# A change to a kernel

A Trainium2 kernel in Tile for eight cores. Each change is traced through the code before it is run; then its result is given, and at the end why.

## The inputs

From the reference program:

~~~python
kernel_name = 'mk_flamingo_gated_d1_seqx_r2_7198af'
~~~

The reference program's inputs, by name, type and shape, before any split over the cores:

~~~text
x: bfloat16 [8, 512, 512]
ctx_1024: bfloat16 [8, 512, 512]
g_xattn: bfloat16 [1]
g_ffn: bfloat16 [1]
L0_xattn_Wq: bfloat16 [512, 512]
L0_xattn_bq: bfloat16 [512]
L0_xattn_Wk: bfloat16 [512, 512]
L0_xattn_bk: bfloat16 [512]
L0_xattn_Wv: bfloat16 [512, 512]
L0_xattn_bv: bfloat16 [512]
L0_xattn_Wo: bfloat16 [512, 512]
L0_xattn_bo: bfloat16 [512]
L0_xattn_w1: bfloat16 [64, 3]
L0_xattn_b1: bfloat16 [64]
L0_xattn_w2: bfloat16 [64, 64]
L0_xattn_b2: bfloat16 [64]
L0_xattn_w3: bfloat16 [1, 64]
L0_xattn_b3: bfloat16 [1]
L0_ffn_w1: bfloat16 [2048, 512]
L0_ffn_w2: bfloat16 [512, 2048]
~~~

## The kernel

This version passes the check below.

~~~python
import math
import concourse.bass as bass
import concourse.tile as tile
from concourse import mybir
from concourse.masks import make_identity
BF = mybir.dt.bfloat16
F32 = mybir.dt.float32
U16 = mybir.dt.uint16
ALU = mybir.AluOpType
ACTF = mybir.ActivationFunctionType
AX = mybir.AxisListType
MAGIC = 12582912.0
EPS = 1e-5
LOG_T_MIN = math.log(0.1)
LOG_T_MAX = math.log(10.0)
def input_shard_spec():
    ax = ("core_a", "core_b", "hbm")
    return {"x": (ax, None, None), "ctx_1024": (ax, None, None)}
def kernel(tc, ins, outs):
    nc = tc.nc
    out = outs[0]
    V, A, G, T = nc.vector, nc.scalar, nc.gpsimd, nc.tensor
    ET = mybir.EngineType
    with (
        tc.sbuf_pool(name="const", bufs=1) as cp,
        tc.sbuf_pool(name="work", bufs=2) as wp,
        tc.sbuf_pool(name="epool", bufs=5) as ep,
        tc.manual_schedule(engines={ET.PE, ET.Activation, ET.DVE}),
    ):
        pE = tc.sbuf_pool(name="early", bufs=1)
        pe = pE.__enter__()
        x_t = [cp.tile([128, 512], BF, name=f"x{t}") for t in range(4)]
        for t in range(4):
            nc.scalar.dma_start(out=x_t[t][:], in_=ins["x"][0, t * 128:(t + 1) * 128, :])
        bq_b = cp.tile([128, 4], BF, name="bq_b")
        bk_b = cp.tile([128, 4], BF, name="bk_b")
        nc.scalar.dma_start(out=bk_b[:], in_=ins["L0_xattn_bk"][:].rearrange("(t p) -> p t", p=128))
        nc.scalar.dma_start(out=bq_b[:], in_=ins["L0_xattn_bq"][:].rearrange("(t p) -> p t", p=128))
        def tload(name, src, cols, rows, pool=cp):
            t = pool.tile([128, cols // 128, rows], BF, name=name)
            nc.sync.dma_start_transpose(out=t[:], in_=src)
            return t
        ctxT = tload("ctxT", ins["ctx_1024"][0], 512, 512, pe)
        WkT = tload("WkT", ins["L0_xattn_Wk"][:, :], 512, 512, pe)
        WqT = tload("WqT", ins["L0_xattn_Wq"][:, :], 512, 512, pe)
        WvT = tload("WvT", ins["L0_xattn_Wv"][:, :], 512, 512, pe)
        w1T = tload("w1T", ins["L0_ffn_w1"][:, :], 512, 2048)
        w2T = tload("w2T", ins["L0_ffn_w2"][:, :], 2048, 512)
        WoT = tload("WoT", ins["L0_xattn_Wo"][:, :], 512, 512)
        bv_b = cp.tile([128, 512], BF, name="bv_b")
        bo_b = cp.tile([128, 512], BF, name="bo_b")
        mw1_b = cp.tile([128, 64, 3], BF, name="mw1_b")
        mw1r = cp.tile([64, 3], BF, name="mw1r")
        mw2_b = cp.tile([64, 64], BF, name="mw2_b")
        sv_b = cp.tile([64, 4], BF, name="sv_b")
        gs_b = cp.tile([128, 3], BF, name="gs_b")
        D = nc.sync
        D.dma_start(out=bv_b[:], in_=ins["L0_xattn_bv"][:].partition_broadcast(128))
        D.dma_start(out=mw2_b[:], in_=ins["L0_xattn_w2"][:, :])
        D.dma_start(out=mw1_b[:], in_=ins["L0_xattn_w1"][:, :].rearrange("a b -> (a b)").partition_broadcast(128).rearrange("p (a b) -> p a b", b=3))
        D.dma_start(out=mw1r[:], in_=ins["L0_xattn_w1"][:, :])
        D.dma_start(out=sv_b[:, 0:1], in_=ins["L0_xattn_b1"][:].rearrange("(p o) -> p o", o=1))
        D.dma_start(out=sv_b[:, 1:2], in_=ins["L0_xattn_b2"][:].rearrange("(p o) -> p o", o=1))
        D.dma_start(out=sv_b[:, 2:3], in_=ins["L0_xattn_w3"][:, :].rearrange("o p -> p o"))
        for i, n in enumerate(("g_xattn", "g_ffn", "L0_xattn_b3")):
            D.dma_start(out=gs_b[:, i:i + 1], in_=ins[n][:].partition_broadcast(128))
        D.dma_start(out=bo_b[:], in_=ins["L0_xattn_bo"][:].partition_broadcast(128))
        ident = cp.tile([128, 128], BF, name="ident")
        make_identity(nc, ident[:])
        mhalf = cp.tile([128, 4], F32, name="mhalf")
        V.memset(mhalf[:], -0.5)
        ones = cp.tile([128, 128], BF, name="ones")
        V.memset(ones[:], 1.0)
        onesf = cp.tile([128, 128], F32, name="onesf")
        V.memset(onesf[:], 1.0)
        zeros = cp.tile([128, 512], BF, name="zeros")
        V.memset(zeros[:], 0.0)
        mask4 = cp.tile([128, 4], F32, name="mask4")
        V.memset(mask4[:], 0.0)
        for j in range(4):
            V.memset(mask4[32 * j:32 * j + 32, j:j + 1], 1.0)
        lnc = cp.tile([128, 1], F32, name="lnc")
        V.memset(lnc[:], math.log(math.sqrt(32.0) / 2.0))
        QTa = cp.tile([128, 8, 512], BF, name="QTa")
        KTa = cp.tile([128, 8, 512], BF, name="KTa")
        Va = cp.tile([128, 4, 16, 33], BF, name="Va")
        rs32 = 1.0 / math.sqrt(32.0)
        bqs = cp.tile([128, 4], F32, name="bqs")
        bks = cp.tile([128, 4], F32, name="bks")
        def rstd_of(mv, n, name):
            r = wp.tile([128, n], F32, name=name)
            ve = wp.tile([128, n], F32, name=name + "e")
            V.tensor_scalar(ve[:], mv, EPS, None, ALU.add)
            G.tensor_tensor(r[:], ve[:], mhalf[:, 0:n], ALU.pow)
            return r
        st = cp.tile([128, 4, 6], F32, name="st")
        mv = cp.tile([128, 4, 2], F32, name="mv")
        for t in range(4):
            V.bn_stats(st[:, t, :], x_t[t][:])
        for t in range(4):
            V.bn_aggr(mv[:, t, :], st[:, t, :])
        r1 = rstd_of(mv[:, :, 1], 4, "r1")
        V.tensor_copy(bks[:], bk_b[:])
        V.tensor_scalar(bqs[:], bq_b[:], rs32, None, ALU.mult)
        xn = pe.tile([128, 4, 512], BF, name="xn")
        xnT = pe.tile([128, 4, 512], BF, name="xnT")
        for t in range(4):
            V.tensor_scalar(xn[:, t, :], x_t[t][:], mv[:, t, 0:1], r1[:, t:t + 1], ALU.subtract, ALU.mult)
        for b in range(2):
            G.memset(KTa[64 * b + 32:64 * b + 64, :, :], 1.0)
            G.memset(QTa[64 * b + 32:64 * b + 64, :, :], 0.0)
        G.memset(Va[:, :, :, 32:33], 1.0)
        QT = cp.tile([128, 4, 512], BF, name="QT")
        KT = cp.tile([128, 4, 512], BF, name="KT")
        SQ = cp.tile([128, 4], F32, name="SQ")
        SK = cp.tile([128, 4], F32, name="SK")
        negm = cp.tile([128, 4, 16], F32, name="negm")
        Z1 = cp.tile([128, 4, 16], F32, name="Z1")
        rZ1 = cp.tile([128, 4, 16], F32, name="rZ1")
        ent = cp.tile([128, 16], F32, name="ent")
        junk = cp.tile([128, 128], F32, name="junk")
        pA = tc.psum_pool(name="psA", bufs=1)
        psA = pA.__enter__()
        def mt(shape, dt, name):
            return psA.tile(shape, dt, name=name, tag="m")
        def proj(W, src, g, name):
            p = mt([128, 512], F32, name)
            for i in range(4):
                T.matmul(p[:], W[:, i, g * 128:(g + 1) * 128], src[:, i, :], start=i == 0, stop=i == 3)
            return p
        def kproj(g):
            p = proj(WkT, ctxT, g, "pk")
            A.activation(KT[:, g, :], p[:], ACTF.Identity, bias=bks[:, g:g + 1], accum_out=SK[:, g:g + 1])
        def qproj(g):
            p = proj(WqT, xnT, g, "pq")
            A.activation(QT[:, g, :], p[:], ACTF.Identity, bias=bqs[:, g:g + 1], scale=rs32, accum_out=SQ[:, g:g + 1])
        def xtr(t):
            pt = psA.tile([128, 4, 128], BF, name="pt", tag="S", bufs=3)
            for i in range(4):
                T.transpose(pt[:, i, :], xn[:, t, i * 128:(i + 1) * 128], ident[:])
            (V.tensor_copy if t % 2 else A.copy)(xnT[:, :, t * 128:(t + 1) * 128], pt[:])
        steps = [(g, qt, u) for g in range(4) for qt in range(4) for u in range(2)]
        St, Et, Pt, Gt = {}, {}, {}, {}
        def p1_S(s):
            g, qt, u = steps[s]
            S = psA.tile([128, 2, 512], F32, name="S", tag="S", bufs=3)
            for jj in range(2):
                j = 2 * u + jj
                T.matmul(S[:, jj, :], QT[32 * j:32 * j + 32, g, qt * 128:(qt + 1) * 128], KT[32 * j:32 * j + 32, g, :], start=True, stop=True)
            St[s] = S
        def p1_max(s):
            g, qt, u = steps[s]
            h0 = 4 * g + 2 * u
            V.tensor_reduce(negm[:, qt, h0:h0 + 2], St[s][:], AX.X, ALU.max, negate=True)
        def p1_exp(s):
            g, qt, u = steps[s]
            h0 = 4 * g + 2 * u
            E = ep.tile([128, 2, 512], BF, name="E", tag="E")
            for jj in range(2):
                A.activation(E[:, jj, :], St[s][:, jj, :], ACTF.Exp, bias=negm[:, qt, h0 + jj:h0 + jj + 1], accum_out=Z1[:, qt, h0 + jj:h0 + jj + 1])
            Et[s] = E
        def p1_P(s):
            g, qt, u = steps[s]
            h0 = 4 * g + 2 * u
            V.reciprocal(rZ1[:, qt, h0:h0 + 2], Z1[:, qt, h0:h0 + 2])
            P = ep.tile([128, 2, 512], BF, name="P")
            for jj in range(2):
                G.tensor_scalar(P[:, jj, :], Et[s][:, jj, :], rZ1[:, qt, h0 + jj:h0 + jj + 1], 0.0, ALU.mult, ALU.add)
            Pt[s] = P
        def p1_gram(s):
            g, qt, u = steps[s]
            if s % 8 == 0:
                Gt[g] = psA.tile([128, 4, 128], F32, name="Gp", tag="g")
                T.matmul(Gt[g][:].rearrange("p a b -> p (a b)"), zeros[:, 0:128], zeros[:], start=True, stop=False, skip_group_check=True)
            for jj in range(2):
                for c in range(4):
                    pc = Pt[s][:, jj, c * 128:(c + 1) * 128]
                    T.matmul(Gt[g][:, 2 * u + jj, :], pc, pc, start=False, stop=(qt == 3 and c == 3), skip_group_check=True)
        def p1_ent(g):
            for j in range(4):
                V.tensor_tensor_reduce(junk[:], Gt[g][:, j, :], ident[:], 1.0, 0.0, ALU.mult, ALU.add, ent[:, 4 * g + j:4 * g + j + 1])
        def vproj(t):
            pv = mt([128, 512], F32, "pv")
            for i in range(4):
                T.matmul(pv[:], ctxT[:, i, t * 128:(t + 1) * 128], WvT[:, i, :], start=i == 0, stop=i == 3)
            V.tensor_tensor(Va[:, t, :, 0:32], pv[:].rearrange("p (h d) -> p h d", d=32), bv_b[:].rearrange("p (h d) -> p h d", d=32), ALU.add)
        w1f = w1T[:].rearrange("p a b -> p (a b)")
        w2f = w2T[:].rearrange("p a b -> p (a b)")
        wsp = {}
        def wabs(n, b):
            wf = (w1f, w2f)[n]
            if (n, b) == (0, 0):
                wsp[0] = mt([128, 2], F32, "wsp")
            absw = wp.tile([128, 2048], BF, name="absw", tag="absw")
            V.tensor_scalar(absw[:].bitcast(U16), wf[:, b * 2048:(b + 1) * 2048].bitcast(U16), 0x7FFF, None, ALU.bitwise_and)
            for i in range(16):
                T.matmul(wsp[0][:, n:n + 1], absw[:, i * 128:(i + 1) * 128], ones[:, 0:1], start=b == 0 and i == 0, stop=b == 3 and i == 15)
        sw = cp.tile([128, 2], F32, name="sw")
        rsw = cp.tile([128, 2], F32, name="rsw")
        swp = cp.tile([128, 2], F32, name="swp")
        sg = cp.tile([128, 2], F32, name="sg")
        tg = cp.tile([128, 2], F32, name="tg")
        gs = cp.tile([128, 3], F32, name="gs")
        def wscale():
            V.tensor_copy(swp[:], wsp[0][:])
            sp = mt([128, 2], F32, "sp")
            T.matmul(sp[:], onesf[:], swp[:], start=True, stop=True)
            V.tensor_scalar(sw[:], sp[:], 1.0 / (2048.0 * 512.0), EPS, ALU.mult, ALU.max)
            V.reciprocal(rsw[:], sw[:])
            V.tensor_scalar(sg[:], sw[:], 1.0 / 127.0, None, ALU.mult)
            V.tensor_scalar(sg[:, 1:2], sg[:, 1:2], tg[:, 1:2], None, ALU.mult)
        def tern(n, c):
            wc = (w1f, w2f)[n][:, c * 2048:(c + 1) * 2048]
            V.tensor_scalar(wc, wc, rsw[:, n:n + 1], 192.0, ALU.mult, ALU.add)
            V.tensor_scalar(wc, wc, 193.0, 191.0, ALU.min, ALU.max)
            if n == 0:
                V.tensor_scalar(wc, wc, 192.0, None, ALU.subtract)
            else:
                G.tensor_scalar(wc, wc, -192.0, 1.0, ALU.add, ALU.mult)
        W1F = cp.tile([128, 3, 64], F32, name="W1F")
        sv = cp.tile([64, 4], F32, name="sv")
        b1p = cp.tile([64, 1], F32, name="b1p")
        w3b = cp.tile([64, 128], F32, name="w3b")
        mw2T = cp.tile([64, 64], F32, name="mw2T")
        def small_prep():
            for f, sc in enumerate((1.0 / (512.0 * 512.0), -1.0 / 512.0, 1.0 / (512.0 * 511.0))):
                V.tensor_scalar(W1F[:, f, :], mw1_b[:, :, f], sc, None, ALU.mult)
            V.tensor_copy(sv[:, 0:3], sv_b[:, 0:3])
            V.tensor_scalar(b1p[:], mw1r[:, 2:3], -1.0 / (512.0 * 511.0), None, ALU.mult)
            V.tensor_tensor(b1p[:], b1p[:], sv[:, 0:1], ALU.add)
            V.tensor_scalar(w3b[:], ones[0:64, :], sv[:, 2:3], None, ALU.mult)
            V.tensor_copy(gs[:], gs_b[:])
            A.activation(tg[:], gs[:, 0:2], ACTF.Tanh)
            w2p = mt([64, 64], BF, "w2p")
            T.transpose(w2p[:], mw2_b[:], ident[0:64, 0:64])
            V.tensor_copy(mw2T[:], w2p[:])
        xb = cp.tile([128, 4, 512], F32, name="xb")
        def xb_prep(t):
            G.tensor_scalar(xb[:, t, :], bo_b[:], tg[:, 0:1], 0.0, ALU.mult, ALU.add)
            G.tensor_tensor(xb[:, t, :], xb[:, t, :], x_t[t][:], ALU.add)
        prod = cp.tile([128, 4], F32, name="prod")
        rm = cp.tile([128, 4, 4], F32, name="rm")
        def mean_feat():
            V.tensor_tensor(prod[:], SQ[:], SK[:], ALU.mult)
            for g in range(4):
                V.tensor_scalar(rm[:, g, :], mask4[:], prod[:, g:g + 1], None, ALU.mult)
        kproj(0)
        kproj(1)
        for t in range(4):
            xtr(t)
        qproj(0)
        p1_S(0)
        p1_max(0)
        kproj(2)
        p1_S(1)
        kproj(3)
        extras = {2: lambda: qproj(1), 5: lambda: qproj(2), 8: lambda: qproj(3),
                  10: small_prep,
                  11: lambda: vproj(0), 12: lambda: vproj(1), 13: lambda: vproj(2), 14: lambda: vproj(3),
                  16: lambda: wabs(0, 0), 17: lambda: wabs(0, 1), 19: lambda: wabs(0, 2), 20: lambda: wabs(0, 3),
                  22: lambda: wabs(1, 0), 23: lambda: wabs(1, 1), 25: lambda: wabs(1, 2), 26: lambda: wabs(1, 3),
                  28: wscale, 29: mean_feat}
        for s in range(32):
            if s + 2 < 32:
                p1_S(s + 2)
            if s + 1 < 32:
                p1_max(s + 1)
            p1_exp(s)
            if s >= 1:
                p1_P(s - 1)
            if s >= 3:
                p1_gram(s - 3)
                if (s - 3) % 8 == 7:
                    p1_ent((s - 3) // 8)
            if s in extras:
                extras[s]()
            if s == 10:
                for j in range(4):
                    dst = slice(64 * (j % 2), 64 * (j % 2) + 32)
                    nc.sync.dma_start(out=KTa[dst, j // 2::2, :], in_=KT[32 * j:32 * j + 32, :, :])
                    nc.sync.dma_start(out=QTa[dst, j // 2::2, :], in_=QT[32 * j:32 * j + 32, :, :])
        nmb = cp.tile([128, 4, 2, 8], BF, name="nmb")
        V.tensor_copy(nmb[:].rearrange("p q b t -> p q t b"), negm[:].rearrange("p q (t b) -> p q t b", b=2))
        mp = mt([16, 512], F32, "mp")
        for qt in range(4):
            T.matmul(mp[:, qt * 128:(qt + 1) * 128], nmb[:, qt, :, :].rearrange("p b t -> p (b t)"), ident[:], start=True, stop=True)
        MT = cp.tile([16, 512], BF, name="MT")
        V.tensor_copy(MT[:], mp[:])
        for b in range(2):
            nc.sync.dma_start(out=QTa[64 * b + 32:64 * b + 33, :, :], in_=MT[8 * b:8 * b + 8, :])
        p1_P(31)
        p1_gram(29)
        h1p = mt([64, 16], F32, "h1p")
        T.matmul(h1p[:], W1F[:, 0, :], rm[:].rearrange("p a b -> p (a b)"), start=True, stop=False)
        for qt in range(4):
            T.matmul(h1p[:], W1F[:, 1, :], negm[:, qt, :], start=False, stop=False)
        p1_gram(30)
        tern(0, 0)
        p1_gram(31)
        p1_ent(3)
        T.matmul(h1p[:], W1F[:, 2, :], ent[:], start=False, stop=True)
        g1 = cp.tile([64, 16], F32, name="g1")
        A.activation(g1[:], h1p[:], ACTF.Gelu, bias=b1p[:])
        tern(0, 1)
        h2p = psA.tile([64, 16], F32, name="h2p", tag="g")
        T.matmul(h2p[:], mw2T[:], g1[:], start=True, stop=True)
        g2 = cp.tile([64, 16], F32, name="g2")
        A.activation(g2[:], h2p[:], ACTF.Gelu, bias=sv[:, 1:2])
        ltp = mt([128, 16], F32, "ltp")
        T.matmul(ltp[:], w3b[:], g2[:], start=True, stop=True)
        lt = cp.tile([128, 16], F32, name="lt")
        V.tensor_scalar(lt[:], ltp[:], gs[:, 2:3], LOG_T_MIN, ALU.add, ALU.max)
        V.tensor_scalar(lt[:], lt[:], LOG_T_MAX, None, ALU.min)
        ct = cp.tile([128, 8], F32, name="ct")
        for b in range(2):
            A.activation(ct[64 * b:64 * b + 64, :], lt[64 * b:64 * b + 64, b::2], ACTF.Exp, bias=lnc[64 * b:64 * b + 64, :], scale=-1.0)
        pA.__exit__(None, None, None)
        pE.__exit__(None, None, None)
        def qscale(t):
            qs = slice(t * 128, t * 128 + 128)
            for p in range(8):
                V.tensor_scalar(QTa[:, p, qs], QTa[:, p, qs], ct[:, p:p + 1], None, ALU.mult)
        pL = tc.sbuf_pool(name="late", bufs=1)
        every = pL.__enter__().tile([128, 4, 8, 512], BF, name="every")
        mine = [cp.tile([128, 512], BF, name=f"mine{t}") for t in range(4)]
        pB = tc.psum_pool(name="psB", bufs=2)
        psB = pB.__enter__()
        S2t, E2t, avt, attn_t, stt = {}, {}, {}, {}, {}
        def p2_S(i):
            t, p = divmod(i, 8)
            qs = slice(t * 128, t * 128 + 128)
            S2 = psB.tile([128, 2, 4, 128], F32, name="S2", tag="S2")
            for c in range(4):
                for b in range(2):
                    r = slice(64 * b, 64 * b + 64)
                    T.matmul(S2[:, b, c, :], KTa[r, p, c * 128:(c + 1) * 128], QTa[r, p, qs], start=True, stop=True)
            S2t[i] = S2
        def p2_exp(i):
            e = ep.tile([128, 2, 4, 128], BF, name="E2", tag="E")
            A.activation(e[:], S2t[i][:], ACTF.Exp)
            E2t[i] = e
        def p2_av(i):
            t, p = divmod(i, 8)
            if p == 0:
                attn_t[t] = wp.tile([128, 16, 32], BF, name="attn")
            if p % 4 == 0:
                avt[0] = psB.tile([128, 8, 33], F32, name="av", tag="av", bufs=2)
            av = avt[0]
            for b in range(2):
                h = 2 * p + b
                for c in range(4):
                    T.matmul(av[:, h % 8, :], E2t[i][:, b, c, :], Va[:, c, h, :], start=c == 0, stop=c == 3)
            if p % 4 == 3:
                half = p // 4
                rz = wp.tile([128, 8], F32, name="rz")
                V.reciprocal(rz[:], av[:, :, 32])
                V.tensor_tensor(attn_t[t][:, 8 * half:8 * half + 8, :], av[:, :, 0:32], rz[:].unsqueeze(2).to_broadcast([128, 8, 32]), ALU.mult)
        def pm(shape, dt, name):
            return psB.tile(shape, dt, name=name, tag="m")
        def tA(t):
            at = attn_t[t][:].rearrange("p h d -> p (h d)")
            pt = pm([128, 4, 128], BF, "pt1")
            for i in range(4):
                T.transpose(pt[:, i, :], at[:, i * 128:(i + 1) * 128], ident[:])
            aT = wp.tile([128, 4, 128], BF, name="aT")
            V.tensor_copy(aT[:], pt[:])
            po = pm([128, 512], F32, "po")
            for g in range(4):
                T.matmul(po[:], aT[:, g, :], WoT[:, g, :], start=g == 0, stop=g == 3)
            x1 = wp.tile([128, 512], F32, name="x1", bufs=3)
            V.scalar_tensor_tensor(x1[:], po[:], tg[:, 0:1], xb[:, t, :], ALU.mult, ALU.add)
            st2 = wp.tile([128, 6], F32, name="st2")
            mv2 = wp.tile([128, 2], F32, name="mv2")
            V.bn_stats(st2[:], x1[:])
            V.bn_aggr(mv2[:], st2[:])
            r2 = rstd_of(mv2[:, 1:2], 1, "r2")
            xc = wp.tile([128, 512], F32, name="xc")
            V.tensor_scalar(xc[:], x1[:], mv2[:, 0:1], None, ALU.subtract)
            am = wp.tile([128, 1], F32, name="am")
            V.tensor_reduce(am[:], xc[:], AX.X, ALU.max, apply_absolute_value=True)
            V.tensor_scalar(am[:], am[:], r2[:], EPS, ALU.mult, ALU.max)
            qs_ = wp.tile([128, 1], F32, name="qs_")
            V.reciprocal(qs_[:], am[:])
            V.tensor_scalar(qs_[:], qs_[:], r2[:], 127.0, ALU.mult, ALU.mult)
            xq = wp.tile([128, 512], BF, name="xq")
            V.tensor_scalar(xc[:], xc[:], qs_[:], MAGIC, ALU.mult, ALU.add)
            V.tensor_scalar(xq[:], xc[:], MAGIC, None, ALU.subtract)
            al = wp.tile([128, 1], F32, name="al")
            V.tensor_scalar(al[:], am[:], sg[:, 0:1], None, ALU.mult)
            stt[t] = dict(x1=x1, xq=xq, al=al)
        def tB0(t):
            d = stt[t]
            pt = pm([128, 4, 128], BF, "pt2")
            for i in range(4):
                T.transpose(pt[:, i, :], d["xq"][:, i * 128:(i + 1) * 128], ident[:])
            d["xqT"] = wp.tile([128, 4, 128], BF, name="xqT")
            V.tensor_copy(d["xqT"][:], pt[:])
            d["H"] = wp.tile([128, 2048], F32, name="H")
            d["hm4"] = wp.tile([128, 4], F32, name="hm4")
        def tB1(t, n):
            d = stt[t]
            ph = pm([128, 512], F32, "ph")
            for i in range(4):
                T.matmul(ph[:], d["xqT"][:, i, :], w1T[:, i, n * 512:(n + 1) * 512], start=i == 0, stop=i == 3)
            hn = d["H"][:, n * 512:(n + 1) * 512]
            A.activation(hn, ph[:], ACTF.Gelu, scale=d["al"][:])
            V.tensor_reduce(d["hm4"][:, n:n + 1], hn, AX.X, ALU.max, apply_absolute_value=True)
        def tC1(t):
            d = stt[t]
            hm = wp.tile([128, 1], F32, name="hm")
            V.tensor_reduce(hm[:], d["hm4"][:], AX.X, ALU.max)
            V.tensor_scalar(hm[:], hm[:], EPS, None, ALU.max)
            hs = wp.tile([128, 1], F32, name="hs")
            V.reciprocal(hs[:], hm[:])
            V.tensor_scalar(hs[:], hs[:], 127.0, None, ALU.mult)
            d["hq"] = wp.tile([128, 2048], BF, name="hq")
            for n in range(4):
                sl = slice(n * 512, (n + 1) * 512)
                V.tensor_scalar(d["H"][:, sl], d["H"][:, sl], hs[:], MAGIC, ALU.mult, ALU.add)
                if n % 2:
                    G.tensor_scalar(d["hq"][:, sl], d["H"][:, sl], -MAGIC, 1.0, ALU.add, ALU.mult)
                else:
                    V.tensor_scalar(d["hq"][:, sl], d["H"][:, sl], MAGIC, None, ALU.subtract)
            d["be"] = wp.tile([128, 1], F32, name="be")
            V.tensor_scalar(d["be"][:], hm[:], sg[:, 1:2], None, ALU.mult)
            d["hqT"] = wp.tile([128, 16, 128], BF, name="hqT")
        def tC2(t, n):
            d = stt[t]
            pt = pm([128, 4, 128], BF, "pt3")
            for i in range(4):
                T.transpose(pt[:, i, :], d["hq"][:, (4 * n + i) * 128:(4 * n + i + 1) * 128], ident[:])
            V.tensor_copy(d["hqT"][:, 4 * n:4 * n + 4, :], pt[:])
        def tC3(t):
            d = stt[t]
            py = pm([128, 512], F32, "py")
            for i in range(16):
                T.matmul(py[:], d["hqT"][:, i, :], w2T[:, i, :], start=i == 0, stop=i == 15)
            V.scalar_tensor_tensor(mine[t][:], py[:], d["be"][:], d["x1"][:], ALU.mult, ALU.add)
        qscale(0)
        for t in range(4):
            xb_prep(t)
        p2_S(0)
        p2_S(1)
        for c in range(2, 4):
            tern(0, c)
        for c in range(4):
            tern(1, c)
        for t in range(1, 4):
            qscale(t)
        with tc.collective(replica_groups=[list(range(8))], shared_outs=[every[:]], sems=4) as cc:
            def send(t):
                cc.remote_dma_broadcast_einops(every[:, t], mine[t][:], remote_sem=cc.sems[t], repeat="R p f -> S p R f")
                cc.wait_inc(cc.sems[t], 16, acquire=[every[:, t]])
                nc.sync.dma_start(out=out[:, t * 128:(t + 1) * 128, :].rearrange("r p f -> p r f"), in_=every[:, t])
            def extra(t, p):
                if p == 0 and t >= 1:
                    tA(t - 1)
                if p == 1 and t >= 2:
                    tC2(t - 2, 0)
                    tC2(t - 2, 1)
                if p == 2 and t >= 2:
                    tC2(t - 2, 2)
                    tC2(t - 2, 3)
                    tC3(t - 2)
                    send(t - 2)
                if p == 4 and t >= 1:
                    tB0(t - 1)
                if p == 5 and t >= 1:
                    for n in range(4):
                        tB1(t - 1, n)
                    tC1(t - 1)
            for i in range(32):
                t, p = divmod(i, 8)
                p2_exp(i)
                p2_av(i)
                if i + 2 < 32:
                    p2_S(i + 2)
                extra(t, p)
            for p in range(8):
                extra(4, p)
            for n in range(4):
                tC2(3, n)
            tC3(3)
            send(3)
        pB.__exit__(None, None, None)
        pL.__exit__(None, None, None)
~~~

## The check

Each version is built for the chip and then run in the instruction-level simulator with its race detector on. The run must end, and the outputs must be finite and agree with the reference within bounds. A version can fail by a data race, a semaphore race, a deadlock, NaN or inf, wrong values, a read of memory that it has not written, or a refusal by the build. The simulator fills memory that was never written with NaN and refuses most reads of bytes that still belong to an earlier tile. Tile gives a tile its slot at its first write; tiles of one tag take their slots in the order in which the code first writes them, while other ready work may be reordered; a deadlock over slots is found when the kernel is built.

## Change 1, to the kernel above

~~~diff
--- before.py
+++ after.py
@@ -25,7 +25,7 @@
         tc.sbuf_pool(name="const", bufs=1) as cp,
         tc.sbuf_pool(name="work", bufs=2) as wp,
         tc.sbuf_pool(name="epool", bufs=5) as ep,
-        tc.manual_schedule(engines={ET.PE, ET.Activation, ET.DVE}),
+        tc.manual_schedule(engines={ET.PE, ET.Activation, ET.DVE, ET.Pool}),
     ):
         pE = tc.sbuf_pool(name="early", bufs=1)
         pe = pE.__enter__()
@@ -87,6 +87,10 @@
         rs32 = 1.0 / math.sqrt(32.0)
         bqs = cp.tile([128, 4], F32, name="bqs")
         bks = cp.tile([128, 4], F32, name="bks")
+        for b in range(2):
+            V.memset(QTa[64 * b + 32:64 * b + 64, :, :], 0.0)
+        warm = cp.tile([128, 1], F32, name="warm")
+        A.activation(warm[:], lnc[:], ACTF.Exp)
         def rstd_of(mv, n, name):
             r = wp.tile([128, n], F32, name=name)
             ve = wp.tile([128, n], F32, name=name + "e")
@@ -107,8 +111,7 @@
         for t in range(4):
             V.tensor_scalar(xn[:, t, :], x_t[t][:], mv[:, t, 0:1], r1[:, t:t + 1], ALU.subtract, ALU.mult)
         for b in range(2):
-            G.memset(KTa[64 * b + 32:64 * b + 64, :, :], 1.0)
-            G.memset(QTa[64 * b + 32:64 * b + 64, :, :], 0.0)
+            G.memset(KTa[64 * b + 32:64 * b + 33, :, :], 1.0)
         G.memset(Va[:, :, :, 32:33], 1.0)
         QT = cp.tile([128, 4, 512], BF, name="QT")
         KT = cp.tile([128, 4, 512], BF, name="KT")
@@ -123,19 +126,19 @@
         psA = pA.__enter__()
         def mt(shape, dt, name):
             return psA.tile(shape, dt, name=name, tag="m")
-        def proj(W, src, g, name):
-            p = mt([128, 512], F32, name)
+        def proj(W, src, g, name, tag="m"):
+            p = psA.tile([128, 512], F32, name=name, tag=tag, bufs=3 if tag == "S" else 1)
             for i in range(4):
                 T.matmul(p[:], W[:, i, g * 128:(g + 1) * 128], src[:, i, :], start=i == 0, stop=i == 3)
             return p
         def kproj(g):
-            p = proj(WkT, ctxT, g, "pk")
+            p = proj(WkT, ctxT, g, "pk", "S")
             A.activation(KT[:, g, :], p[:], ACTF.Identity, bias=bks[:, g:g + 1], accum_out=SK[:, g:g + 1])
         def qproj(g):
-            p = proj(WqT, xnT, g, "pq")
+            p = proj(WqT, xnT, g, "pq", "S" if g == 0 else "m")
             A.activation(QT[:, g, :], p[:], ACTF.Identity, bias=bqs[:, g:g + 1], scale=rs32, accum_out=SQ[:, g:g + 1])
         def xtr(t):
-            pt = psA.tile([128, 4, 128], BF, name="pt", tag="S", bufs=3)
+            pt = psA.tile([128, 4, 128], BF, name="pt", tag="mg"[t % 2])
             for i in range(4):
                 T.transpose(pt[:, i, :], xn[:, t, i * 128:(i + 1) * 128], ident[:])
             (V.tensor_copy if t % 2 else A.copy)(xnT[:, :, t * 128:(t + 1) * 128], pt[:])
@@ -246,14 +249,14 @@
                 V.tensor_scalar(rm[:, g, :], mask4[:], prod[:, g:g + 1], None, ALU.mult)
         kproj(0)
         kproj(1)
+        kproj(2)
         for t in range(4):
             xtr(t)
+        kproj(3)
         qproj(0)
         p1_S(0)
         p1_max(0)
-        kproj(2)
         p1_S(1)
-        kproj(3)
         extras = {2: lambda: qproj(1), 5: lambda: qproj(2), 8: lambda: qproj(3),
                   10: small_prep,
                   11: lambda: vproj(0), 12: lambda: vproj(1), 13: lambda: vproj(2), 14: lambda: vproj(3),
@@ -332,7 +335,7 @@
             S2 = psB.tile([128, 2, 4, 128], F32, name="S2", tag="S2")
             for c in range(4):
                 for b in range(2):
-                    r = slice(64 * b, 64 * b + 64)
+                    r = slice(64 * b, 64 * b + 33)
                     T.matmul(S2[:, b, c, :], KTa[r, p, c * 128:(c + 1) * 128], QTa[r, p, qs], start=True, stop=True)
             S2t[i] = S2
         def p2_exp(i):
@@ -437,14 +440,13 @@
                 T.matmul(py[:], d["hqT"][:, i, :], w2T[:, i, :], start=i == 0, stop=i == 15)
             V.scalar_tensor_tensor(mine[t][:], py[:], d["be"][:], d["x1"][:], ALU.mult, ALU.add)
         qscale(0)
-        for t in range(4):
-            xb_prep(t)
         p2_S(0)
         p2_S(1)
         for c in range(2, 4):
             tern(0, c)
         for c in range(4):
             tern(1, c)
+            xb_prep(c)
         for t in range(1, 4):
             qscale(t)
         with tc.collective(replica_groups=[list(range(8))], shared_outs=[every[:]], sems=4) as cc:
~~~

### Trace

1. The hunks in order.
 - `manual_schedule` gains `ET.Pool`.
 - `V.memset` of QTa partitions 32–63 and 96–127 appears early; a `warm` tile receives an Exp activation of `lnc`.
 - `G.memset` of KTa shrinks to partitions 32 and 96; the Pool memset of QTa goes.
 - `proj` takes a tag: kproj and qproj(0) use "S" (three slots), the other qproj calls stay on "m".
 - `xtr` moves from "S" to "m"/"g" alternately.
 - kproj(2) and kproj(3) move ahead of p1_S(0).
 - `p2_S` reads 33 partitions per half instead of 64.
 - `xb_prep(c)` moves behind `tern(1, c)`.

2. PSUM space in psA. "S" keeps three slots whose largest tile is `[128, 2, 512]` F32, 4 KiB, so 6 banks. "m" is 1 bank and "g" is 1 bank: 8 of 8. The pk tile (2 KiB) fits an S slot; pt is 4·128·2 = 1024 bytes and fits a bank of "m" or "g". The explicit `bufs=... else 1` agrees with the pool's `bufs=1`. This fits exactly.

3. Can the new tag order deadlock? The PE order is kproj 0, 1, 2 (S slots 0, 1, 2), xtr 0–3 (m, g, m, g), kproj(3) (S0), qproj(0) (S1), p1_S(0) (S2), p1_S(1) (S0), then p1_S(2) in trip s=0 (S1).
 - ACT order: warm, KT0, KT1, KT2, copies for xtr 0 and 2, KT3, QT0.
 - DVE order: statistics, bks, bqs, xn, copies for xtr 1 and 3, max 0.
 - kproj(3) needs S0 freed by KT0, which is earlier on ACT and needs only bks and kproj(0). xtr(2) needs "m" freed by the ACT copy of xtr(0), behind KT2, which needs kproj(2), ahead of it on PE. xtr(3) needs "g" freed by the DVE copy of xtr(1).
 - p1_S(0) needs S2 freed by KT2; p1_S(1) needs S0 freed by KT3; p1_S(2) needs S1 freed by QT0, whose inputs are all earlier.
 Every wait points backward in program order, so no cycle forms here.

4. Later users of the same slots. The first Gp is at s=3, taking "g" after xtr(3)'s copy; qproj(1) at s=2 takes "m" after the ACT copy of xtr(2). In the middle, s=16 starts wsp on "m" after pv of vproj(3) at s=14 is read by DVE. wsp stays live until wscale copies it at s=28, and no "m" tile is first written between: extras 17–26 reuse `wsp[0]`. mean_feat at 29 uses no PSUM. At the end, h2p takes "g" after p1_ent(3). The slots turn over.

5. Do the moved projections read written data? kproj(2) needs ctxT, WkT and bks, loaded or written beforehand. qproj(0) reads all of xnT after the four xtr copies. p1_S(0) reads QT and KT at g=0 only. SK and SQ are complete before mean_feat at s=29. Nothing is read early.

6. Pool in program order. Its queue becomes: identity work, the pow of r1, KTa and Va memsets, p1_P trips 0 to 31, then tern(1,0), xb_prep(0), …, tern(1,3), xb_prep(3), then r2 and hq work inside the collective.
 - r1's pow waits for DVE's `ve` and mhalf, both earlier; DVE's xn waits for that pow, which no longer stands behind anything but the identity work.
 - p1_P(s-1) needs E and Z1 of the preceding trip. E has five slots: E(s) is written in trip s and its last reader is p1_P(s) in trip s+1. P(s) is written in trip s+1 and read by gram in trip s+3; three live of five.
 - The last Pool calls, such as hq of tC1(3), need only DVE work printed before them.
 Could a send block Pool? The lines inside `remote_dma_broadcast_einops` and `wait_inc` are not printed. Even if they sit on Pool, send(0) at t=2, p=2 depends on tC3(0), printed just above, and each core broadcasts before it waits. Then r2 for tA(2) comes at t=3. No printed dependency points forward.

7. xb_prep after the move. It reads bo_b (DMA), tg (small_prep at s=10) and x_t. The first reader is `x1` in tA(0), at t=1, p=0, after all four calls. The scalar operand tg is SBUF and Pool touches no PSUM. x_t and xb live in `cp`, so the exit of `early` does not concern them. The data stands before its reader.

8. QTa and KTa coverage, with 33 rows. KTa 0–31 and 64–95 come from the DMAs at s=10, dst `64 * (j % 2)`, tiles `j // 2::2`, so all eight p. Rows 32 and 96 are 1.0. Rows 33–63 and 97–127 are now never written: does anything read them? The only KTa reader is p2_S, with r = 0:33 and 64:97. QTa is read on all 128 partitions by qscale: 0–31 and 64–95 by DMA, 32 and 96 by the MT DMA over the zeroed row, 33–63 and 97–127 zero from `V.memset`. So no unwritten byte is reached.
 Does the sum change? The dropped rows contributed 1.0·0.0 = 0, so S2 is unchanged. Row 32 gives negm·ct·1, since `qscale` scales that row too.

9. Is a 33-row operand legal? Starts are 0 and 64, which are legal row positions. 33 rows touch row strips 0–1 and 2–3, disjoint between b=0 and b=1. The Trainium skill (PSUM page) says different row tiles must not write one bank together; S2's b stride is 4·128·4 = 2048 bytes, so b=0 and b=1 lie in separate banks. Both operands start in the same place and have the same count, 33. The output spans 128 partitions. Legal by these rules.

10. Small new operands. `V.memset` on starts 32 and 96 covers 32 partitions, SBUF bf16, with no input, so the two-input quadrant hazard does not arise. The MT and QT DMAs overwrite or adjoin those bytes, and Tile tracks the write order. `warm` reads `lnc`, whose `V.memset` is printed earlier; warm has no reader and finite content, exp of about 1.04. The one-partition KTa memsets start at 32 and 96.

11. SBUF. Growth is only warm, one 32-byte slot per partition. Sum: const about 91776 bytes, work 60288, epool 20480, late 32768, total 205312 against the usable space of about 208 KiB that the Trainium skill's SBUF page gives; about 7 KiB remains.

12. Weighing. The riskiest new access is p2_S against the unwritten KTa rows 33–63; `r = slice(64 * b, 64 * b + 33)` keeps it to written rows, and QTa's rows for qscale are zeroed by the new memset. The next risk is Pool's fixed order around the collective, where unprinted lines leave some doubt but every printed dependency points backward. The forecast is a pass.

Verdict before the run: it passes the check (chance of passing: 85 in 100).

### Result

The version passed the check.

## Why change 1 passed

A near version read memory that it had not written, or went out of bounds:

~~~text
concourse.bass_interp.WorkerFailure: Worker process crashed during simulation: 1 (exit code 1), 2 (exit code 1), 3 (exit code 1), 4 (exit code 1), 5 (exit code 1), 6 (exit code 1), 7 (exit code 1), 8 (exit code 1)
Worker 1 raised RuntimeError: Attempt to read data for sbuf tensor QTa_173 (id: 33) accessed memory that's partially uninitialized
(The other workers' errors are in this exception's `raised`, and on stderr.)
~~~

From that version to this one:

~~~diff
--- before.py
+++ after.py
@@ -88,4 +88,6 @@
         bqs = cp.tile([128, 4], F32, name="bqs")
         bks = cp.tile([128, 4], F32, name="bks")
+        for b in range(2):
+            V.memset(QTa[64 * b + 32:64 * b + 64, :, :], 0.0)
         warm = cp.tile([128, 1], F32, name="warm")
         A.activation(warm[:], lnc[:], ACTF.Exp)
~~~

The easiest place to break is QTa's padding. Row 32 of each half holds the MT row, written by `out=QTa[64 * b + 32:64 * b + 33, :, :]`; the head data arrive by DMA in partitions 0–31 and 64–95. Before `qscale` rewrites QTa in place, only a memset writes 33–63 and 97–127.

`p2_S` no longer needs those rows, because `r = slice(64 * b, 64 * b + 33)` stops at 33. But `qscale` runs `V.tensor_scalar(QTa[:, p, qs], QTa[:, p, qs], ct[:, p:p + 1], None, ALU.mult)` on all 128 partitions, so it still reads them. The change drops the Pool memset of QTa and adds `V.memset(QTa[64 * b + 32:64 * b + 64, :, :], 0.0)`.

The near version lacks only that loop, and the simulator stopped at `QTa_173`, "partially uninitialized". The message does not name the reader; by the code it is `qscale`, the only printed reader of rows 33–63 and 97–127. The rule is the check's: no read of memory that was never written.

KTa needs no such fill: its only reader is `p2_S`, and `G.memset(KTa[64 * b + 32:64 * b + 33, :, :], 1.0)` covers its last row. The dropped products were 1.0 times 0.0, so S2 keeps its value. Behaviour on the chip was not run.

The trace in hindsight. The forecast was right. Step 8 decided it: it separated the readers of KTa (`p2_S` alone) from those of QTa (`p2_S` and `qscale` over 128 partitions) and credited the new `V.memset`. The near version's message confirms that risk.

Step 11 is slightly false: "total 205312". The const tiles recount to 91808 bytes with `warm`, so the total is 205344; about 7,500 bytes of about 208 KiB remain and the conclusion stands.

Step 6 left open whether the wait could block Pool. By the settled facts `cc.wait_inc` by default executes nothing and holds no engine, so that doubt closes; the broadcast's own lines remain unprinted, and the pass shows no deadlock in the simulator. The slot order of steps 3 and 4 also built.

To carry over. When a matmul's partition range is narrowed and the padding fill is trimmed with it, list every other reader of each padded tensor; here a full-partition `qscale` still needs QTa's rows filled, while KTa's rows can go.
